# A change to a kernel

A Trainium2 kernel in raw Bass. Each change is traced through the code before it is run; then its result is given, and at the end why.

## The inputs

From the reference program:

~~~python
kernel_name = 'mk_cond_seq_d4_seqx_r4_28f910'
~~~

The reference program's inputs, by name, type and shape:

~~~text
x: float32 [64, 64, 512]
itok_B_1_2: int32 [64]
itok_B_17_1546: int32 [64]
_lenS: int32 [64]
L0_cond_W_down: float32 [3, 512, 256]
L0_cond_b_down: float32 [3, 256]
L0_cond_W_up: float32 [3, 256, 512]
L0_cond_b_up: float32 [3, 512]
L0_cond_gamma: float32 [3, 512]
L0_cond_beta: float32 [3, 512]
L1_cond_Wq: float32 [512, 512]
L1_cond_Wk: float32 [512, 512]
L1_cond_Wv: float32 [512, 512]
L1_cond_Wp: float32 [512, 512]
L1_cond_bp: float32 [512]
L1_cond_cW1: float32 [512, 2048]
L1_cond_cb1: float32 [2048]
L1_cond_cW2: float32 [2048, 512]
L1_cond_cb2: float32 [512]
L1_cond_mW1: float32 [1024, 2048]
L1_cond_mb1: float32 [2048]
L1_cond_mW2: float32 [2048, 512]
L1_cond_mb2: float32 [512]
L2_cond_W_down: float32 [3, 512, 256]
L2_cond_b_down: float32 [3, 256]
L2_cond_W_up: float32 [3, 256, 512]
L2_cond_b_up: float32 [3, 512]
L2_cond_gamma: float32 [3, 512]
L2_cond_beta: float32 [3, 512]
L3_cond_W_down: float32 [3, 512, 256]
L3_cond_b_down: float32 [3, 256]
L3_cond_W_up: float32 [3, 256, 512]
L3_cond_b_up: float32 [3, 512]
L3_cond_ln_w: float32 [3, 512]
L3_cond_ln_b: float32 [3, 512]
~~~

## The kernel

This version passes the check below. Parts that the changes do not touch are left out, as marked.

~~~python
from contextlib import ExitStack
import concourse.bass as bass
from concourse import mybir
F32 = mybir.dt.float32
F32R = mybir.dt.float32r
I32 = mybir.dt.int32
ALU = mybir.AluOpType
ACT = mybir.ActivationFunctionType
AX = mybir.AxisListType.X
P = 128
NSEQ = 64
LEN = 64
D = 512
KD = D // P
BN = 256
KB = BN // P
ROLES = 3
HID = 4 * D
CH = HID // D
GS = 8
NG = NSEQ // GS + ROLES - 1
SLOTS = NG * GS
GT = GS * LEN // P
# ... lines 24 to 26 left out
SBT = NSEQ * LEN // SB
TT = SBT // P
NH = SBT // 512
HT = TT // NH
# ... lines 31 to 33 left out
LN_EPS = 1e-5
SCALE = float(D) ** -0.5
WROW = KD * BN + KB * D + KB
def product(pe, out, terms):
    last = None
    for i, ((lh, ll), (rh, rl)) in enumerate(terms):
        pe.matmul(out, lh, rh, start=(i == 0), stop=False)
        pe.matmul(out, lh, rl, start=False, stop=False)
        last = pe.matmul(out, ll, rh, start=False, stop=(i == len(terms) - 1))
    return last
def route(nc, consts, roles, codes, cb2):
    tab_src, tab_dst, tab_row, target_bias, ident = consts
    with ExitStack() as ctx:
        def sb(name, shape, dt=F32):
            return ctx.enter_context(nc.sbuf_tensor(name, shape, dt))
        def sem(name):
            return ctx.enter_context(nc.semaphore(name))
# ... lines 51 to 55 left out
        before = sb("before", [NSEQ, NSEQ])
# ... lines 57 to 79 left out
        ps_slot = ctx.enter_context(nc.psum_tensor("ps_slot", [P, 512], F32))
# ... lines 81 to 87 left out
        def _(sp):
            sp.dma_start(role_i[:], roles).then_inc(small_in, 16)
            sp.dma_start(codes_i[:], codes.broadcast_to([P, NSEQ])).then_inc(small_in, 16)
            sp.dma_start(cb2_sb[:], cb2).then_inc(small_in, 16)
        @block.gpsimd
        def _(pool):
            pool.memset(ident[:], 0.0).then_inc(made, 1)
            pool.memset(before[:], 1.0).then_inc(made, 1)
# ... lines 96 to 114 left out
        def _(v):
# ... lines 116 to 130 left out
            step(v.tensor_scalar(up_i[:], ps_rank[:, ROLES:2 * ROLES], float(GS - 1), None, ALU.add))
# ... lines 132 to 134 left out
            step(v.tensor_tensor(base[:, 2:3], base[:, 1:2], up_r[:, 1:2], ALU.add))
            step(v.tensor_tensor(place[:], base[:], ps_rank[:, 0:ROLES], ALU.add))
            step(v.tensor_tensor(placed[:], place[:], onehot[:], ALU.mult))
            step(v.reduce_sum(slot[:], placed[:], axis=AX))
            step(v.tensor_scalar(off_slot[:], iota_slot[:], -1.0, seq_off[:], ALU.mult, ALU.add))
            step(v.scalar_tensor_tensor(out=at_slot[:], in0=iota_slot[:], scalar=slot[:], in1=off_slot[:],
                                        op0=ALU.is_equal, op1=ALU.mult))
            step(v.tensor_copy(at_row[:], at_slot[:].rearrange("b (s a) -> b s a", a=1)
                               .broadcast_to([NSEQ, SLOTS, SROWS])))
            assert steps[0] == 19
            step(v.tensor_scalar(past1[:], iota_grp[:], base[0:1, 1:2], None, ALU.is_ge))
            step(v.tensor_scalar(past2[:], iota_grp[:], base[0:1, 2:3], None, ALU.is_ge))
            step(v.tensor_tensor(role_at[:], past1[:], past2[:], ALU.add))
            for layer in range(3):
                step(v.tensor_scalar(tab_row[:, layer * NG:(layer + 1) * NG], role_at[:],
                                     float(ROLES * layer), None, ALU.add))
            v.wait_ge(slots, 1)
            step(v.scalar_tensor_tensor(out=rows[:], in0=ps_slot[:, 0:NG], scalar=float(SROWS),
                                        in1=slot_rows[:], op0=ALU.mult, op1=ALU.add))
            step(v.tensor_copy(tab_dst[:, NG:2 * NG], rows[:]))
            for half in range(2):
                step(v.tensor_scalar(tab_src[:, half * NG:(half + 1) * NG], rows[:], float(NROWS - 1), None, ALU.min))
            step(v.tensor_copy(tab_dst[:, 0:NG], rows[:]))
        @block.tensor
        def _(pe):
            pe.wait_ge(made, 11)
            pe.wait_ge(dve, 3)
            pe.matmul(ps_rank[:, 0:ROLES], before[:], onehot[:], start=True, stop=True)
            pe.matmul(ps_rank[:, ROLES:2 * ROLES], ones[:], onehot[:], start=True, stop=True)\
                .then_inc(ranks, 1)
            pe.wait_ge(dve, 19)
            for n in range(NG):
                last = pe.matmul(ps_slot[:, n:n + 1], at_row[:, n * GS:(n + 1) * GS, :].rearrange("b s r -> b (s r)"),
                                 ones[:, 0:1], start=True, stop=True)
            last.then_inc(slots, 1)
def ffn_layers(nc, tag, consts, layers, src, mid, dst, w_packed, rows_packed, w_raw, fold=None):
    tab_src, tab_dst, tab_row, _, ident = consts
    NL = len(layers)
    NJ = NG * NL
# ... lines 174 to 179 stand in the diff
        def sb(name, shape, dt=F32, at=None):
            size = 1
# ... lines 182 to 191 stand in the diff
            return ctx.enter_context(nc.semaphore(f"{tag}_{name}"))
        IN_SPARE = 5 if NL > 1 else 0
# ... lines 194 to 212 stand in the diff
        neg_mean = pair("neg_mean", [P, GT])
        power = sb("power", [P, GT])
        rstd = pair("rstd", [P, GT])
        shift = pair("shift", [P, GT])
        turned = [ctx.enter_context(nc.psum_tensor(f"{tag}_turned{i}", [P, HALF, KD * P], F32)) for i in range(2)]
        bank_D = [ctx.enter_context(nc.psum_tensor(f"{tag}_down{i}", [P, 512], F32)) for i in range(KB)]
        bank_U = [ctx.enter_context(nc.psum_tensor(f"{tag}_up{i}", [P, 512], F32)) for i in range(2)]
        x_in = [sem(f"x_in{u}") for u in range(2)]
# ... lines 221 to 226 stand in the diff
        rows_hi = sem("rows_hi")
        rows_lo = sem("rows_lo")
        row_ready = sem("row_ready")
        out_row_ready = sem("out_row_ready")
        const_ready = sem("const_ready")
        tr_done = sem("tr_done")
        xhi_done = sem("xhi_done")
        xlo_done = sem("xlo_done")
        wdhi_done = sem("wdhi_done")
        wdlo_done = sem("wdlo_done")
        wuhi_done = sem("wuhi_done")
        wulo_done = sem("wulo_done")
        down_done = sem("down_done")
        gelu_done = sem("gelu_done")
        hhi_done = sem("hhi_done")
        hlo_done = sem("hlo_done")
        up_done = sem("up_done")
        y_done = sem("y_done")
        bn_done = sem("bn_done")
        aggr_done = sem("aggr_done")
        moments_done = sem("moments_done")
        rstd_done = sem("rstd_done")
        norm_done = sem("norm_done")
        mul_done = sem("mul_done")
        add_done = sem("add_done")
# ... lines 252 to 291 stand in the diff
                if j < NG:
                    pe.wait_ge(x_in[j % 2], 16 * (j // 2 + 1))
                else:
                    pe.wait_ge(add_done, 2 * (j - NG) + 2)
                if j:
                    pe.wait_ge(xlo_done, 2 * j)
                for t in range(GT):
                    for k in range(KD):
                        last = pe.transpose(turned[t // HALF][:, t % HALF, k * P:(k + 1) * P],
                                            x[j % NX][:, t, k * P:(k + 1) * P], ident[:])
                    if t % HALF == HALF - 1:
                        last.then_inc(tr_done, 1)
            def down(j):
                u = j % 2
                pe.wait_ge(xlo_done, 2 * j + 2)
                pe.wait_ge(wdlo_done, j + 1)
                for m in range(KB):
                    if j:
                        pe.wait_ge(hlo_done, KB * (j - 1) + m + 1)
                    ms = slice(m * P, (m + 1) * P)
# ... lines 312 to 337 stand in the diff
                left, right = pairs[f]
                pe.wait_ge(fold_in[f], 32)
                for m in tiles:
                    if f:
                        pe.wait_ge(raw_in[0], 16 // KD * (m + 1))
                    for k in range(KD):
                        last = pe.matmul(turned[m // HALF][:, m % HALF, :], left[:, k * D + m * P:k * D + (m + 1) * P],
                                         right[:, k * D:(k + 1) * D], start=(k == 0), stop=(k == KD - 1))
                    last.then_inc(fold_mm, 1)
# ... lines 347 to 362 stand in the diff
            def split_down(j):
                u = j % 2
# ... lines 365 to 394 stand in the diff
                for m in range(KD):
                    act.wait_ge(fold_mm, KD * f + m + 1)
                    act.activation(w_raw[f][:, m * D:(m + 1) * D], turned[m // HALF][:, m % HALF, :], ACT.Copy)\
                       .then_inc(fold[3][f], 16 // KD)
            split_down(0)
# ... lines 400 to 434 stand in the diff
                v.tensor_tensor(xT_lo[:, :, cs].rearrange("p k (i t) -> p i k t", i=HALF),
                                turned[i][:].rearrange("p i (k t) -> p i k t", k=KD),
                                xT_hi[:, :, cs].bitcast(F32).rearrange("p k (i t) -> p i k t", i=HALF),
                                ALU.subtract).then_inc(xlo_done, 1)
            def hidden_lo(j, m):
                v.wait_ge(hhi_done, KB * j + m + 1)
                v.tensor_tensor(h_lo[j % 2][:, m, :], bank_D[m][:], h_hi[j % 2][:, m, :].bitcast(F32),
                                ALU.subtract).then_inc(hlo_done, 1)
            def residual(j, t):
                v.wait_ge(up_done, GT * j + t + 1)
                v.tensor_tensor(x[j % NX][:, t, :], bank_U[t % 2][:], x[j % NX][:, t, :], ALU.add).then_inc(y_done, 1)
            def statistics(j, t):
                v.wait_ge(y_done, GT * j + t + 1)
                v.bn_stats(stats[:, t, :], x[j % NX][:, t, :]).then_inc(bn_done, 1)
            def aggregate(j):
                u = j % 2
                for t in range(GT):
                    v.wait_ge(bn_done, GT * j + t + 1)
                    v.bn_aggr(mean_var[:, t, :], stats[:, t, :]).then_inc(aggr_done, 1)
                if j >= 2:
                    v.wait_ge(rstd_done, 2 * (j - 2) + 2)
# ... lines 456 to 481 stand in the diff
                    residual(j - 1, 3)
# ... lines 483 to 525 stand in the diff
                    pool.wait_ge(stored[j % 2], 16 * ((j - NX) // 2 + 1))
                pool.wait_ge(row_ready, j + 1)
                pool.indirect_dma_start(out=x[j % NX][:].rearrange("p t n -> p (t n)"), out_offset=None, in_=src,
                                        in_offset=bass.IndirectOffsetOnAxis(ap=src_row[j][:], axis=0))\
# ... lines 530 to 538 stand in the diff
                pool.indirect_dma_start(out=dst, out_offset=bass.IndirectOffsetOnAxis(ap=dst_row[g][:], axis=0),
# ... lines 540 to 567 stand in the diff
def core_layer(nc, consts, early, units_a, units_b, units_c, fold_m, fold_v, bias_cols, src, dst):
    _, _, _, target_bias, ident = consts
    w_rows, first_c, places, raw_in = early
    w_raw = [w[:, 0:KD * D] for w in w_rows]
    NA, NBU, NC = 2 * CH + 1, 2 * CH + 1, CH
    TILES = KD * NH
    HTILES = 2 * CH * TILES
    with ExitStack() as ctx:
        place = [nc.sbuf_base]
        def sb(name, shape, dt=F32, at=None):
            size = 1
            for x in shape[1:]:
                size *= x
            if at is None:
                unit = 512 if 4 * size >= 2048 else 32
                at = (place[0] + unit - 1) // unit * unit
                place[0] = at + 4 * size
                where[name] = at
            return nc.alloc_sbuf_tensor_at(name, shape, dt, offset=at)
        where = {}
        def sem(name):
            return ctx.enter_context(nc.semaphore(name))
        x_tok = sb("x_tok", [P, TT, D])
        base = x_tok[:].rearrange("p t n -> p (t n)")
        cms = base.rearrange("p (k n) -> p k n", k=KD)
        acc = sb("acc", [P, KD, SBT])
        xc_hi = sb("xc_hi", [P, KD, SBT], F32R)
        xc_lo = sb("xc_lo", [P, KD, SBT], F32R)
        o_hi = sb("o_hi", [P, KD, SBT], F32R, at=places["o_hi"])
        o_lo = sb("o_lo", [P, KD, SBT], F32R, at=places["o_lo"])
        h_hi = sb("h_hi", [P, KD, SBT], F32R)
        h_lo = sb("h_lo", [P, KD, SBT], F32R)
        a_hi = h_hi[:].rearrange("p k n -> p (k n)")[:, 0:KD * 512].rearrange("p (k n) -> p k n", k=KD)
        a_lo = h_lo[:].rearrange("p k n -> p (k n)")[:, 0:KD * 512].rearrange("p (k n) -> p k n", k=KD)
        yT = sb("yT", [P, KD, 512], at=where["h_hi"] + 4 * KD * 512)
        stage = sb("stage", [P, TT, D], at=where["h_lo"])
        w_hi = {s: sb(f"w_hi{s}", [P, KD, D], F32R) for s in "ABC"}
        w_lo = {s: sb(f"w_lo{s}", [P, KD, D], F32R, at=places["first_c"] if s == "C" else None) for s in "ABC"}
        g = [sb(f"g{i}", [P, 512]) for i in range(2)]
# ... lines 607 to 612 left out
        bias = sb("bias_cols", [P, 2 * HID // P + 2 * KD])
        cb1, mb1 = bias[:, 0:HID // P], bias[:, HID // P:2 * HID // P]
        bp, mb2 = bias[:, 2 * HID // P:2 * HID // P + KD], bias[:, 2 * HID // P + KD:]
        bank = [ctx.enter_context(nc.psum_tensor(f"bank{i}", [P, 512], F32)) for i in range(8)]
        x_in = [sem(f"x_in{i}") for i in range(XP)]
        bias_in = sem("bias_in")
# ... lines 619 to 621 left out
        tr_done = sem("tr_done")
        xraw_done = sem("xraw_done")
        xhi_done = sem("xhi_done")
        xlo_done = sem("xlo_done")
# ... lines 626 to 645 left out
        gelu_done = sem("gelu_done")
        hhi_done = sem("hhi_done")
# ... lines 648 to 657 left out
        def settled(eng):
            eng.sem_inc(met, 1)
# ... lines 660 to 663 left out
        def _(sp):
            def load_a(s, k, unit):
                sp.wait_ge(lo_done["A"], NA * s + k)
                sp.dma_start(w_raw[0], unit).then_inc(raw_in[0], 16)
            def load_bc(s, before_b, before_c, unit):
                sp.wait_ge(lo_done["B"], NBU * s + before_b)
                settled(sp)
                sp.wait_ge(lo_done["C"], NC * s + before_c)
                sp.dma_start(w_raw[1], unit).then_inc(raw_in[1], 16)
# ... lines 673 to 676 left out
            sp.dma_start(bias[:], bias_cols).then_inc(bias_in, 16)
            load_x(0)
            for i, to in enumerate((fold_m, fold_v)):
                sp.wait_ge(raw_in[i], 16)
                sp.dma_start(to, w_raw[i]).then_inc(fold_stored, 16)
            sp.wait_ge(fold_stored, 32)
            def super_block(s, more):
# ... lines 684 to 688 left out
                for c in range(CH):
# ... lines 690 to 692 left out
                    if more and c == 0:
                        sp.wait_ge(sum_ready, TILES * s + TILES)
                        load_x(s + 1)
                for t in range(TT):
                    sp.wait_ge(fin_done, TT * s + TT + t + 1)
                    sp.dma_start(dst[bass.ds(s * SBT + t * P, P), :], stage[:, t, :]).then_inc(stored[t % 2], 16)
                for i in range(2):
                    sp.wait_ge(stored[i], 8 * TT * s + 8 * TT)
# ... lines 701 to 705 left out
        def _(pe):
# ... lines 707 to 710 left out
            def super_block(s):
                for t in range(TT):
# ... lines 713 to 715 left out
                    for k in range(KD):
                        last = pe.transpose(bank[t][:, k * P:(k + 1) * P], x_tok[:, t, k * P:(k + 1) * P], ident[:])
                    last.then_inc(tr_done, 1)
                def query(n):
                    pe.wait_ge(xlo_done, TT * s + HT * (n + 1))
                    for m in range(KD):
                        product(pe, bank[m][:], unit_terms("A", m, xc_hi, xc_lo, n)).then_inc(y_mm, 1)
                def scores(n):
                    pe.wait_ge(y_done, TILES * s + KD * (n + 1))
                    if n == 0:
                        pe.wait_ge(xlo_done, TT * s + HT + 1)
                    for i in range(HT):
                        t = HT * n + i
                        for k in range(KD):
                            last = pe.matmul(bank[4 + n][:, i * P:(i + 1) * P], yT[:, k, i * P:(i + 1) * P],
                                             acc[:, k, t * P:(t + 1) * P], start=(k == 0), stop=(k == KD - 1))
                    last.then_inc(s_mm, 1)
                def turn_probs(n):
                    pe.wait_ge(probs_done, 2 * NH * s + 2 * (n + 1))
                    for i in range(HT):
                        last = pe.transpose(bank[6 + n][:, i * P:(i + 1) * P], probs[:, i, :], ident[:])
                    last.then_inc(pt_mm, 1)
                def attend(n):
                    pe.wait_ge(pt_done, NH * s + n + 1)
                    for i in range(HT):
                        for k in range(KD):
                            last = pe.matmul(bank[i][:, k * P:(k + 1) * P], x_tok[:, HT * n + i, k * P:(k + 1) * P],
                                             probsT[:, i, :], start=True, stop=True)
                        last.then_inc(av_mm, 1)
# ... lines 745 to 765 left out
                def hidden(c, q, units):
                    n, j = q % NH, q // NH
                    if q >= 4:
                        pe.wait_ge(gelu_done, HTILES * s + TILES * c + q - 3)
                    product(pe, bank[q % 4][:], units(j, n)).then_inc(hid_mm, 1)
                def out_tiles(c, slot_b):
                    pe.wait_ge(lo_done["B"], slot_b)
                    for n in range(NH):
                        pe.wait_ge(hlo_done, HTILES * s + TILES * c + TILES - NH + 1 + n)
                        for m in range(KD):
# ... lines 776 to 778 left out
                            product(pe, bank[4 + r % 4][:], unit_terms("B", m, h_hi, h_lo, n)).then_inc(out_mm, 1)
# ... lines 780 to 786 left out
                with pe.Fori(0, CH) as c:
# ... lines 788 to 795 left out
                    for q in range(4):
# ... lines 797 to 799 left out
                        for i, ((lh, ll), (rh, rl)) in enumerate(unit_terms("C", j, xc_hi, xc_lo, n)):
                            pe.matmul(bank[q][:], lh, rh, start=False, stop=False)
                            pe.matmul(bank[q][:], lh, rl, start=False, stop=False)
                            last = pe.matmul(bank[q][:], ll, rh, start=False, stop=(i == KD - 1))
                        last.then_inc(hid_mm, 1)
# ... lines 805 to 808 left out
                for t in range(TT):
                    if t % HT == 0:
                        pe.wait_ge(acc_done, HTILES * (s + 1) - TILES + KD * (t // HT + 1))
                    for m in range(KD):
                        last = pe.transpose(bank[t][:, m * P:(m + 1) * P], acc[:, m, t * P:(t + 1) * P], ident[:])
                    last.then_inc(fin_mm, 1)
# ... lines 815 to 817 left out
        def _(act):
            def split(slot, n_raw, raw=None):
                i = 0 if slot == "A" else 1
                act.wait_ge(raw_in[i], 16 * n_raw)
                act.activation(w_hi[slot][:].rearrange("p k n -> p (k n)"), w_raw[i] if raw is None else raw, ACT.Copy).then_inc(hi_done[slot], 1)
            def super_block(s):
                nb = (NBU + NC) * s
                for t in range(TT):
                    act.wait_ge(tr_done, TT * s + t + 1)
                    tile = bank[t][:].rearrange("p (k t) -> p k t", k=KD)
                    act.activation(acc[:, :, t * P:(t + 1) * P], tile, ACT.Copy).then_inc(xraw_done, 1)
                    act.activation(xc_hi[:, :, t * P:(t + 1) * P], tile, ACT.Copy).then_inc(xhi_done, 1)
                def query(n):
                    for m in range(KD):
                        act.wait_ge(y_mm, TILES * s + KD * n + m + 1)
                        act.activation(yT[:, m, :], bank[m][:], ACT.Copy).then_inc(y_done, 1)
# ... lines 834 to 836 left out
                def turned(n):
                    act.wait_ge(pt_mm, NH * s + n + 1)
                    act.activation(probsT[:].rearrange("p i t -> p (i t)"), bank[6 + n][:], ACT.Copy).then_inc(pt_done, 1)
                def attended(n):
                    for i in range(HT):
                        act.wait_ge(av_mm, TT * s + HT * n + i + 1)
                        act.activation(a_hi[:, :, i * P:(i + 1) * P], bank[i][:].rearrange("p (k t) -> p k t", k=KD),
                                       ACT.Copy).then_inc(ahi_done, 1)
                def output(n):
                    for m in range(KD):
                        act.wait_ge(o_mm, TILES * s + KD * n + m + 1)
                        act.activation(o_hi[:, m, cols(n)], bank[4 + 2 * (m % 2)][:], ACT.Identity,
                                       bias=bp[:, m:m + 1]).then_inc(ohi_done, 1)
# ... lines 850 to 861 left out
                def chunk(c, bias_at):
                    for q in range(TILES):
                        n, j = q % NH, q // NH
                        at = HTILES * s + TILES * c + q + 1
                        act.wait_ge(hid_mm, at)
                        if q >= 2:
                            act.wait_ge(hlo_done, at - 2)
                        settled(act)
                        act.activation(g[q % 2][:], bank[q % 4][:], ACT.Gelu,
                                       bias=bias_at(j)).then_inc(gelu_done, 1)
                        act.wait_ge(gelu_done, at)
                        act.activation(h_hi[:, j, cols(n)], g[q % 2][:], ACT.Copy).then_inc(hhi_done, 1)
# ... lines 874 to 878 left out
                for r in range(TILES):
                    n, m = r // KD, r % KD
                    act.wait_ge(acc_done, HTILES * s + TILES * (CH - 1) + r + 1)
                    act.activation(xc_hi[:, m, cols(n)], cms[:, m, cols(n)], ACT.Copy).then_inc(chi_done, 1)
# ... lines 883 to 888 left out
            act.wait_ge(bias_in, 16)
# ... lines 890 to 895 left out
        def _(v):
            def split(slot, n, raw=None):
                i = 0 if slot == "A" else 1
                v.wait_ge(hi_done[slot], n)
                v.tensor_tensor(w_lo[slot][:].rearrange("p k n -> p (k n)"), w_raw[i] if raw is None else raw,
                                w_hi[slot][:].bitcast(F32).rearrange("p k n -> p (k n)"), ALU.subtract).then_inc(lo_done[slot], 1)
            def super_block(s):
                for t in range(TT):
                    v.wait_ge(xhi_done, TT * s + t + 1)
                    v.tensor_tensor(xc_lo[:, :, t * P:(t + 1) * P], bank[t][:].rearrange("p (k t) -> p k t", k=KD),
                                    xc_hi[:, :, t * P:(t + 1) * P].bitcast(F32), ALU.subtract).then_inc(xlo_done, 1)
                def softmax(n):
                    v.wait_ge(s_mm, NH * s + n + 1)
                    at = NH * s + n
# ... lines 910 to 929 left out
                def attended(n):
                    for i in range(HT):
                        v.wait_ge(ahi_done, TT * s + HT * n + i + 1)
                        cs = slice(i * P, (i + 1) * P)
# ... lines 934 to 949 left out
                def hidden_lo(c):
                    for q in range(TILES):
                        n, j = q % NH, q // NH
                        v.wait_ge(hhi_done, HTILES * s + TILES * c + q + 1)
                        v.tensor_tensor(h_lo[:, j, cols(n)], g[q % 2][:], h_hi[:, j, cols(n)].bitcast(F32),
                                        ALU.subtract).then_inc(hlo_done, 1)
# ... lines 956 to 1013 left out
def build(nc, x, roles, codes, cb2, wqT, wkT, wvT, wp, w_packed, rows_packed,
# ... lines 1015 to 1022 left out
    with ExitStack() as ctx:
        def sb(name, shape, dt=F32):
            return ctx.enter_context(nc.sbuf_tensor(name, shape, dt))
        consts = (sb("tab_src", [P, 2 * NG], I32), sb("tab_dst", [P, 2 * NG], I32), sb("tab_row", [1, 3 * NG], I32),
                  sb("target_bias", [P, KD, NSEQ]), sb("ident", [P, P]))
        route(nc, consts, roles, codes, cb2)
        w_raw = [sb(f"w_raw{i}", [P, WROW]) for i in range(2)]
# ... lines 1030 to 1034 left out
        raw_in = [ctx.enter_context(nc.semaphore(f"raw_in{i}")) for i in range(2)]
        fold_in = [ctx.enter_context(nc.semaphore(f"fold_in{i}")) for i in range(2)]
# ... lines 1037 to 1039 left out
        ffn_layers(nc, "first", consts, (0,), x, None, x1, w_packed, rows_packed, w_raw,
                   fold=(loads, ((factors[0], factors[1]), (factors[2], factors[3])), fold_in, raw_in))
# ... lines 1042 to 1044 left out
def kernel(x, itok_B_1_2, itok_B_17_1546, _lenS,
# ... lines 1046 to 1061 left out
    w_packed = np.concatenate([packed_linear(w_down), packed_linear(w_up),
# ... lines 1063 to 1089 left out
~~~

## The check

Each version is built for the chip and then run in the instruction-level simulator with its race detector on. The run must end, and the outputs must be finite and agree with the reference within bounds. A version can fail by a data race, a semaphore race, a deadlock, NaN or inf, wrong values, a read of memory that it has not written, or a refusal by the build. The simulator fills memory that was never written with NaN and refuses most reads of bytes that still belong to an earlier tile.

## Change 1, to the kernel above

~~~diff
--- before.py
+++ after.py
@@ -174,6 +174,7 @@
     NX = NG if NL > 1 else 6
     NB = ROLES * NL
     HALF = GT // 2
+    DOWN = KD * BN
     with ExitStack() as ctx:
         spare = nc.sbuf_base - 4 * (5 * KD * D + 8)
         place = [(nc.sbuf_base + 127) // 128 * 128]
@@ -182,10 +183,12 @@
             for n in shape[1:]:
                 size *= n
             if at is None:
-                unit = 512 if 4 * size >= 512 else 32
+                unit = 512 if 4 * size >= 512 else 16
                 at = (place[0] + unit - 1) // unit * unit
                 place[0] = at + 4 * size
+            where[name] = at
             return nc.alloc_sbuf_tensor_at(f"{tag}_{name}", shape, dt, offset=at)
+        where = {}
         def pair(name, shape, dt=F32):
             return [sb(f"{name}{u}", shape, dt) for u in range(2)]
         def sem(name):
@@ -194,19 +197,22 @@
         x = [sb(f"x{i}", [P, GT, D], at=spare + 4 * GT * D * i if i < IN_SPARE else None) for i in range(NX)]
         xT_hi = sb("xT_hi", [P, KD, 512], F32R)
         xT_lo = sb("xT_lo", [P, KD, 512], F32R)
+        raw_rows = sb("raw_rows", [P, NB * D], at=where["xT_hi"])
         wd_hi = pair("wd_hi", [P, KD, BN], F32R)
         wd_lo = pair("wd_lo", [P, KD, BN], F32R)
-        wu_hi = pair("wu_hi", [P, KB, D], F32R)
-        wu_lo = pair("wu_lo", [P, KB, D], F32R)
+        wu_hi = sb("wu_hi", [P, NB, KB, D], F32R)
+        wu_lo = sb("wu_lo", [P, NB, KB, D], F32R)
         h_hi = pair("h_hi", [P, KB, 512], F32R)
         h_lo = pair("h_lo", [P, KB, 512], F32R)
-        gain = pair("gain", [P, 2, D])
+        if NL > 1:
+            gain = [w[:, DOWN:DOWN + 2 * D].rearrange("p (a n) -> p a n", a=2) for w in w_raw]
+        else:
+            gain = [g[:] for g in pair("gain", [P, 2, D])]
         up_rows = sb("up_rows", [P, NB * D], F32R)
-        raw_rows = sb("raw_rows", [P, NB * D])
         pick = sb("pick", [P, P], F32R)
         src_row = [sb(f"src_row{g}", [P, 1], I32) for g in range(NG)]
         dst_row = [sb(f"dst_row{g}", [P, 1], I32) for g in range(NG)]
-        bias_down = pair("bias_down", [P, KB])
+        bias_down = sb("bias_down", [P, NB, KB])
         stats = sb("stats", [P, GT, 6])
         mean_var = sb("mean_var", [P, GT, 2])
         var_eps = pair("var_eps", [P, GT])
@@ -221,6 +227,8 @@
         stored = [sem(f"stored{u}") for u in range(2)]
         w_in = [sem(f"w_in{u}") for u in range(2)]
         gain_in = [sem(f"gain_in{u}") for u in range(2)]
+        wu_in = sem("wu_in")
+        bias_in = sem("bias_in")
         rows_in = sem("rows_in")
         pick_made = sem("pick_made")
         rows_zeroed = sem("rows_zeroed")
@@ -252,40 +260,53 @@
         last_mul = sem("last_mul")
         last_add = sem("last_add")
         fold_mm = sem("fold_mm")
+        def row_of(eng, j):
+            at = layers[j // NG] * NG + j % NG
+            return eng.value_load(tab_row[0:1, at:at + 1], min_val=0, max_val=3 * ROLES - 1)
+        def own_row(eng, j):
+            at = layers[j // NG] * NG + j % NG
+            low = ROLES * (layers[j // NG])
+            return eng.value_load(tab_row[0:1, at:at + 1], min_val=low, max_val=low + ROLES - 1) - layers[0] * ROLES
         block = ctx.enter_context(nc.Block())
         @block.sync
         def _(sp):
-            def row_of(j):
-                at = layers[j // NG] * NG + j % NG
-                return sp.value_load(tab_row[0:1, at:at + 1], min_val=0, max_val=3 * ROLES - 1)
-            def load_weights(j):
+            def load_down(j):
                 if j >= 2:
-                    sp.wait_ge(wdhi_done, 2 * (j - 2) + 2)
+                    sp.wait_ge(wdhi_done, j - 1)
                     sp.wait_ge(wdlo_done, j - 1)
-                    sp.wait_ge(wulo_done, j - 1)
-                sp.dma_start(w_raw[j % 2][:], w_packed[bass.ds(row_of(j), 1)].rearrange("a p n -> (a p) n"))\
+                sp.dma_start(w_raw[j % 2][:, 0:DOWN],
+                             w_packed[bass.ds(row_of(sp, j), 1), :, 0:DOWN].rearrange("a p n -> (a p) n"))\
                   .then_inc(w_in[j % 2], 16)
+            def load_up(r):
+                sp.dma_start(wu_lo[:, r].bitcast(F32).rearrange("p k n -> p (k n)"),
+                             w_packed[layers[0] * ROLES + r, :, DOWN:DOWN + KB * D]).then_inc(wu_in, 16)
             def load_gain(j):
                 if j >= 2:
                     sp.wait_ge(add_done, 2 * (j - 2) + 2)
-                sp.dma_start(gain[j % 2][:].rearrange("p a n -> p (a n)"),
-                             rows_packed[bass.ds(row_of(j), 1), 1:3, :].rearrange("r a n -> r (a n)").broadcast_to([P, 2 * D]))\
+                sp.dma_start(gain[j % 2].rearrange("p a n -> p (a n)"),
+                             rows_packed[bass.ds(row_of(sp, j), 1), 1:3, :].rearrange("r a n -> r (a n)").broadcast_to([P, 2 * D]))\
                   .then_inc(gain_in[j % 2], 16)
-            load_weights(0)
+            load_down(0)
+            sp.dma_start(bias_down[:], w_packed[layers[0] * ROLES:layers[0] * ROLES + NB, :, DOWN + KB * D:WROW]
+                         .rearrange("r p n -> p r n")).then_inc(bias_in, 16)
             sp.wait_ge(rows_zeroed, 1)
             for p in (0, 32):
                 sp.dma_start(raw_rows[p:p + 1, :].rearrange("p (r n) -> p r n", r=NB),
                              rows_packed[layers[0] * ROLES:layers[0] * ROLES + NB, 0:1, :].rearrange("r a n -> a r n"))\
                   .then_inc(rows_in, 16)
-            load_weights(1)
+            for r in range(ROLES):
+                load_up(r)
+            load_down(1)
             ahead = (1, 2, 3, NJ - 2, NJ - 1)
             for j in range(NJ):
                 if j + 2 < NJ:
-                    load_weights(j + 2)
+                    load_down(j + 2)
                 load_gain(j)
                 if fold and j in ahead:
                     to, of, loaded = fold[0][ahead.index(j)]
                     sp.dma_start(to, of).then_inc(loaded, 16)
+                if NL > 1 and j < ROLES:
+                    load_up(ROLES + j)
         @block.tensor
         def _(pe):
             def transposes(j):
@@ -312,26 +333,27 @@
                     product(pe, bank_D[m][:], [((wd_hi[u][:, k, ms], wd_lo[u][:, k, ms]),
                                                 (xT_hi[:, k, :], xT_lo[:, k, :])) for k in range(KD)])\
                         .then_inc(down_done, 1)
-            def up(j):
+            def up(j, tiles, row):
                 u = j % 2
-                at = layers[j // NG] * NG + j % NG
-                row = pe.value_load(tab_row[0:1, at:at + 1], min_val=layers[0] * ROLES, max_val=layers[0] * ROLES + NB - 1)
-                own = up_rows[:, bass.ds(row * D - layers[0] * ROLES * D, D)]
+                own = up_rows[:, bass.ds(row * D, D)]
+                hi = [wu_hi[:, bass.ds(row, 1), k, :].rearrange("p a n -> p (a n)") for k in range(KB)]
+                lo = [wu_lo[:, bass.ds(row, 1), k, :].rearrange("p a n -> p (a n)") for k in range(KB)]
                 pe.wait_ge(hlo_done, KB * j + KB)
-                pe.wait_ge(wulo_done, j + 1)
                 if j == 0:
+                    pe.wait_ge(wulo_done, ROLES)
                     pe.wait_ge(rows_lo, 1)
                     pe.wait_ge(pick_made, 2)
-                for t in range(GT):
+                if NL > 1 and j == NG:
+                    pe.wait_ge(wulo_done, NB)
+                for t in tiles:
                     if j or t >= 2:
                         pe.wait_ge(y_done, GT * j + t - 1)
                     ts = slice(t * P, (t + 1) * P)
                     pe.matmul(bank_U[t % 2][:], pick[:], own, start=True, stop=False)
                     for k in range(KB):
-                        pe.matmul(bank_U[t % 2][:], h_hi[u][:, k, ts], wu_hi[u][:, k, :], start=False, stop=False)
-                        pe.matmul(bank_U[t % 2][:], h_hi[u][:, k, ts], wu_lo[u][:, k, :], start=False, stop=False)
-                        last = pe.matmul(bank_U[t % 2][:], h_lo[u][:, k, ts], wu_hi[u][:, k, :],
-                                         start=False, stop=(k == KB - 1))
+                        pe.matmul(bank_U[t % 2][:], h_hi[u][:, k, ts], hi[k], start=False, stop=False)
+                        pe.matmul(bank_U[t % 2][:], h_hi[u][:, k, ts], lo[k], start=False, stop=False)
+                        last = pe.matmul(bank_U[t % 2][:], h_lo[u][:, k, ts], hi[k], start=False, stop=(k == KB - 1))
                     last.then_inc(up_done, 1)
             def fold_tiles(f, tiles):
                 _, pairs, fold_in, raw_in = fold
@@ -347,16 +369,19 @@
             transposes(0)
             for j in range(NJ):
                 down(j)
+                if j:
+                    row = own_row(pe, j - 1)
+                    up(j - 1, range(1), row)
                 if j + 1 < NJ:
                     transposes(j + 1)
                 elif fold:
+                    pe.wait_ge(xlo_done, 2 * NJ)
                     fold_tiles(0, range(KD // 2))
                 if j:
-                    up(j - 1)
-                if fold and j == NJ - 1:
-                    fold_tiles(0, range(KD // 2, KD))
-            up(NJ - 1)
+                    up(j - 1, range(1, GT), row)
+            up(NJ - 1, range(GT), own_row(pe, NJ - 1))
             if fold:
+                fold_tiles(0, range(KD // 2, KD))
                 fold_tiles(1, range(KD))
         @block.scalar
         def _(act):
@@ -365,30 +390,29 @@
                 act.wait_ge(w_in[u], 16 * (j // 2 + 1))
                 if j >= 2:
                     act.wait_ge(down_done, KB * (j - 2) + KB)
-                act.activation(wd_hi[u][:].rearrange("p k n -> p (k n)"), w_raw[u][:, 0:KD * BN], ACT.Copy).then_inc(wdhi_done, 1)
-                act.activation(bias_down[u][:], w_raw[u][:, KD * BN + KB * D:WROW], ACT.Copy).then_inc(wdhi_done, 1)
-            def split_up(j):
-                u = j % 2
-                if j >= 2:
+                act.activation(wd_hi[u][:].rearrange("p k n -> p (k n)"), w_raw[u][:, 0:DOWN], ACT.Copy).then_inc(wdhi_done, 1)
+            def split_up(r):
+                act.wait_ge(wu_in, 16 * ROLES * (r // ROLES + 1))
+                act.activation(wu_hi[:, r].rearrange("p k n -> p (k n)"),
+                               wu_lo[:, r].bitcast(F32).rearrange("p k n -> p (k n)"), ACT.Copy).then_inc(wuhi_done, 1)
+            def transposed_hi(j, i):
+                act.wait_ge(tr_done, 2 * j + i + 1)
+                if j:
+                    act.wait_ge(down_done, KB * (j - 1) + KB)
+                cs = slice(i * HALF * P, (i + 1) * HALF * P)
+                act.activation(xT_hi[:, :, cs].rearrange("p k (i t) -> p i k t", i=HALF),
+                               turned[i][:].rearrange("p i (k t) -> p i k t", k=KD), ACT.Copy).then_inc(xhi_done, 1)
+            def gelu(j, m, row):
+                act.wait_ge(down_done, KB * j + m + 1)
+                act.activation(bank_D[m][:], bank_D[m][:], ACT.Gelu,
+                               bias=bias_down[:, bass.ds(row, 1), m:m + 1].rearrange("p a b -> p (a b)")).then_inc(gelu_done, 1)
+                if j >= 2 and m == 0:
                     act.wait_ge(up_done, GT * (j - 2) + GT)
-                act.activation(wu_hi[u][:].rearrange("p k n -> p (k n)"),
-                               w_raw[u][:, KD * BN:KD * BN + KB * D], ACT.Copy).then_inc(wuhi_done, 1)
-            def transposed_hi(j):
-                for i in range(2):
-                    act.wait_ge(tr_done, 2 * j + i + 1)
-                    cs = slice(i * HALF * P, (i + 1) * HALF * P)
-                    act.activation(xT_hi[:, :, cs].rearrange("p k (i t) -> p i k t", i=HALF),
-                                   turned[i][:].rearrange("p i (k t) -> p i k t", k=KD), ACT.Copy).then_inc(xhi_done, 1)
-            def gelu(j):
-                act.wait_ge(wdhi_done, 2 * j + 2)
-                for m in range(KB):
-                    act.wait_ge(down_done, KB * j + m + 1)
-                    act.activation(bank_D[m][:], bank_D[m][:], ACT.Gelu, bias=bias_down[j % 2][:, m:m + 1]).then_inc(gelu_done, 1)
-                    act.wait_ge(gelu_done, KB * j + m + 1)
-                    act.activation(h_hi[j % 2][:, m, :], bank_D[m][:], ACT.Copy).then_inc(hhi_done, 1)
-            def norm(j):
+                act.wait_ge(gelu_done, KB * j + m + 1)
+                act.activation(h_hi[j % 2][:, m, :], bank_D[m][:], ACT.Copy).then_inc(hhi_done, 1)
+            def norm(j, tiles):
                 act.wait_ge(rstd_done, 2 * j + 2)
-                for t in range(GT):
+                for t in tiles:
                     act.activation(x[j % NX][:, t, :], x[j % NX][:, t, :], ACT.Identity,
                                    scale=rstd[j % 2][:, t:t + 1], bias=shift[j % 2][:, t:t + 1]).then_inc(norm_done, 1)
             def folded(f):
@@ -400,35 +424,46 @@
             act.wait_ge(rows_in, 32)
             act.wait_ge(rows_zeroed, 2)
             act.activation(up_rows[0:64, :], raw_rows[0:64, :], ACT.Copy).then_inc(rows_hi, 1)
-            transposed_hi(0)
+            for r in range(ROLES):
+                split_up(r)
+            split_down(1)
+            act.wait_ge(rows_lo, 1)
+            act.wait_ge(bias_in, 16)
+            for i in range(2):
+                transposed_hi(0, i)
             for j in range(NJ):
-                split_up(j)
-                gelu(j)
+                row = own_row(act, j)
+                for m in range(KB):
+                    gelu(j, m, row)
+                if j >= 2:
+                    norm(j - 2, range(HALF))
                 if j + 1 < NJ:
-                    split_down(j + 1)
-                    transposed_hi(j + 1)
+                    for i in range(2):
+                        transposed_hi(j + 1, i)
                 if j >= 2:
-                    norm(j - 2)
-            norm(NJ - 2)
+                    norm(j - 2, range(HALF, GT))
+                if j + 2 < NJ:
+                    split_down(j + 2)
+                if NL > 1 and 2 <= j < 2 + ROLES:
+                    split_up(ROLES + j - 2)
+            norm(NJ - 2, range(GT))
             if fold:
                 act.wait_ge(wdlo_done, NJ)
-                act.wait_ge(wulo_done, NJ)
                 folded(0)
-            norm(NJ - 1)
+            norm(NJ - 1, range(GT))
             if fold:
                 folded(1)
         @block.vector
         def _(v):
             def split_down(j):
                 u = j % 2
-                v.wait_ge(wdhi_done, 2 * j + 1)
-                v.tensor_tensor(wd_lo[u][:].rearrange("p k n -> p (k n)"), w_raw[u][:, 0:KD * BN],
+                v.wait_ge(wdhi_done, j + 1)
+                v.tensor_tensor(wd_lo[u][:].rearrange("p k n -> p (k n)"), w_raw[u][:, 0:DOWN],
                                 wd_hi[u][:].bitcast(F32).rearrange("p k n -> p (k n)"), ALU.subtract).then_inc(wdlo_done, 1)
-            def split_up(j):
-                u = j % 2
-                v.wait_ge(wuhi_done, j + 1)
-                v.tensor_tensor(wu_lo[u][:].rearrange("p k n -> p (k n)"), w_raw[u][:, KD * BN:KD * BN + KB * D],
-                                wu_hi[u][:].bitcast(F32).rearrange("p k n -> p (k n)"), ALU.subtract).then_inc(wulo_done, 1)
+            def split_up(r):
+                v.wait_ge(wuhi_done, r + 1)
+                v.tensor_tensor(wu_lo[:, r].rearrange("p k n -> p (k n)"), wu_lo[:, r].bitcast(F32).rearrange("p k n -> p (k n)"),
+                                wu_hi[:, r].bitcast(F32).rearrange("p k n -> p (k n)"), ALU.subtract).then_inc(wulo_done, 1)
             def transposed_lo(j, i):
                 v.wait_ge(xhi_done, 2 * j + i + 1)
                 cs = slice(i * HALF * P, (i + 1) * HALF * P)
@@ -456,26 +491,36 @@
                 v.wait_ge(aggr_done, GT * j + GT)
                 v.tensor_scalar(var_eps[u][:], mean_var[:, :, 1], LN_EPS, None, ALU.add).then_inc(moments_done, 1)
                 v.tensor_scalar(neg_mean[u][:], mean_var[:, :, 0], -1.0, None, ALU.mult).then_inc(moments_done, 1)
+            def gain_shift(j, tiles, before):
+                v.wait_ge(gain_in[j % 2], 16 * (j // 2 + 1))
+                for i, t in enumerate(tiles):
+                    v.wait_ge(norm_done, GT * j + t + 1)
+                    v.tensor_tensor(x[j % NX][:, t, :], x[j % NX][:, t, :], gain[j % 2][:, 0, :], ALU.mult).then_inc(last_mul, 1)
+                for i, t in enumerate(tiles):
+                    v.wait_ge(last_mul, before + i + 1)
+                    v.tensor_tensor(x[j % NX][:, t, :], x[j % NX][:, t, :], gain[j % 2][:, 1, :], ALU.add).then_inc(last_add, 1)
             split_down(0)
             v.wait_ge(rows_hi, 1)
             v.tensor_tensor(up_rows[32:33, :], raw_rows[32:33, :], up_rows[32:33, :].bitcast(F32), ALU.subtract)\
              .then_inc(rows_lo, 1)
+            for r in range(ROLES):
+                split_up(r)
             for i in range(2):
                 transposed_lo(0, i)
             for j in range(NJ):
-                split_up(j)
-                hidden_lo(j, 0)
                 if j + 1 < NJ:
                     split_down(j + 1)
-                hidden_lo(j, 1)
+                for m in range(KB):
+                    hidden_lo(j, m)
+                if j:
+                    residual(j - 1, 0)
                 if j + 1 < NJ:
                     transposed_lo(j + 1, 0)
                 if j:
-                    residual(j - 1, 0)
+                    residual(j - 1, 1)
                 if j + 1 < NJ:
                     transposed_lo(j + 1, 1)
                 if j:
-                    residual(j - 1, 1)
                     statistics(j - 1, 0)
                     residual(j - 1, 2)
                     statistics(j - 1, 1)
@@ -483,43 +528,39 @@
                     statistics(j - 1, 2)
                     statistics(j - 1, 3)
                     aggregate(j - 1)
+                if NL > 1 and 2 <= j < 2 + ROLES:
+                    split_up(ROLES + j - 2)
             j = NJ - 1
             for t in range(GT):
                 residual(j, t)
                 statistics(j, t)
             aggregate(j)
-            v.wait_ge(gain_in[j % 2], 16 * (j // 2 + 1))
-            for t in range(GT):
-                v.wait_ge(norm_done, GT * j + t + 1)
-                v.tensor_tensor(x[j % NX][:, t, :], x[j % NX][:, t, :], gain[j % 2][:, 0, :], ALU.mult).then_inc(last_mul, 1)
-                if t:
-                    v.wait_ge(last_mul, t)
-                    v.tensor_tensor(x[j % NX][:, t - 1, :], x[j % NX][:, t - 1, :], gain[j % 2][:, 1, :], ALU.add).then_inc(last_add, 1)
-            v.wait_ge(last_mul, GT)
-            v.tensor_tensor(x[j % NX][:, GT - 1, :], x[j % NX][:, GT - 1, :], gain[j % 2][:, 1, :], ALU.add).then_inc(last_add, 1)
+            gain_shift(j - 1, range(HALF), 0)
+            gain_shift(j, range(GT), HALF)
         @block.gpsimd
         def _(pool):
             def rstd_shift(j):
                 u = j % 2
                 pool.wait_ge(moments_done, 2 * j + 2)
+                if j >= 2:
+                    pool.wait_ge(norm_done, GT * (j - 2) + GT)
                 pool.tensor_tensor(rstd[u][:], var_eps[u][:], power[:], ALU.pow).then_inc(rstd_done, 1)
                 pool.wait_ge(rstd_done, 2 * j + 1)
                 pool.tensor_tensor(shift[u][:], neg_mean[u][:], rstd[u][:], ALU.mult).then_inc(rstd_done, 1)
-            def gain_shift(j):
+            def gain_shift(j, halves):
                 u = j % 2
                 pool.wait_ge(gain_in[u], 16 * (j // 2 + 1))
-                for i in range(2):
+                for i in halves:
                     ts = slice(i * HALF, (i + 1) * HALF)
                     pool.wait_ge(norm_done, GT * j + (i + 1) * HALF)
                     pool.tensor_tensor(x[j % NX][:, ts, :], x[j % NX][:, ts, :],
                                        gain[u][:, 0:1, :].broadcast_to([P, HALF, D]), ALU.mult).then_inc(mul_done, 1)
-                for i in range(2):
+                for n, i in enumerate(halves):
                     ts = slice(i * HALF, (i + 1) * HALF)
-                    pool.wait_ge(mul_done, 2 * j + i + 1)
+                    pool.wait_ge(mul_done, 2 * j + n + 1)
                     pool.tensor_tensor(x[j % NX][:, ts, :], x[j % NX][:, ts, :],
                                        gain[u][:, 1:2, :].broadcast_to([P, HALF, D]), ALU.add).then_inc(add_done, 1)
             def gather(j):
-                pool.tensor_copy(src_row[j][:], tab_src[:, j:j + 1]).then_inc(row_ready, 1)
                 if j >= 2:
                     pool.wait_ge(tr_done, 2 * (j - 2) + 2)
                 if j >= NX:
@@ -530,9 +571,11 @@
                     .then_inc(x_in[j % 2], 16)
             def scatter(j):
                 g = j % NG
-                pool.tensor_copy(dst_row[g][:], tab_dst[:, NG + g:NG + g + 1]).then_inc(out_row_ready, 1)
                 if j == NJ - 1:
-                    pool.wait_ge(last_add, GT)
+                    pool.wait_ge(last_add, HALF + GT)
+                elif j == NJ - 2:
+                    pool.wait_ge(last_add, HALF)
+                    pool.wait_ge(add_done, 2 * j + 1)
                 else:
                     pool.wait_ge(add_done, 2 * j + 2)
                 pool.wait_ge(out_row_ready, g + 1)
@@ -540,28 +583,35 @@
                                         in_=x[j % NX][:].rearrange("p t n -> p (t n)"), in_offset=None)\
                     .then_inc(stored[g % 2], 16)
             pool.memset(raw_rows[:], 0.0).then_inc(rows_zeroed, 1)
+            for j in range(2):
+                pool.tensor_copy(src_row[j][:], tab_src[:, j:j + 1]).then_inc(row_ready, 1)
+                gather(j)
             pool.memset(up_rows[:].bitcast(F32), 0.0).then_inc(rows_zeroed, 1)
-            pool.wait_ge(rows_zeroed, 2)
-            gather(0)
-            gather(1)
             pool.memset(power[:], -0.5).then_inc(const_ready, 1)
             pool.memset(pick[:].bitcast(F32), 0.0).then_inc(const_ready, 1)
             pool.wait_ge(const_ready, 2)
             for i, p in enumerate((0, 32)):
                 pool.memset(pick[p:p + 1, :].bitcast(F32), 1.0).then_inc(pick_made, 1)
                 pool.wait_ge(pick_made, i + 1)
+            for j in range(2, NG):
+                pool.tensor_copy(src_row[j][:], tab_src[:, j:j + 1]).then_inc(row_ready, 1)
+            for g in range(NG):
+                pool.tensor_copy(dst_row[g][:], tab_dst[:, NG + g:NG + g + 1]).then_inc(out_row_ready, 1)
             for j in range(NJ):
                 if j + 2 < NG:
                     gather(j + 2)
                 if j >= 2:
                     rstd_shift(j - 2)
-                    gain_shift(j - 2)
-                    if j - 2 >= NJ - NG:
-                        scatter(j - 2)
+                if j >= 3:
+                    gain_shift(j - 3, range(2))
+                    if j - 3 >= NJ - NG:
+                        scatter(j - 3)
+            gain_shift(NJ - 3, range(2))
+            scatter(NJ - 3)
             rstd_shift(NJ - 2)
-            gain_shift(NJ - 2)
+            rstd_shift(NJ - 1)
+            gain_shift(NJ - 2, range(1, 2))
             scatter(NJ - 2)
-            rstd_shift(NJ - 1)
             scatter(NJ - 1)
             for u in range(2):
                 pool.wait_ge(stored[u], 16 * (NG // 2))
~~~

### Trace

1. The hunks, in order.
- `DOWN = KD * BN` = 1024. Small allocations align to 16 bytes, and `where` records offsets.
- `raw_rows` moves onto `xT_hi`. `wu_hi`/`wu_lo` become one buffer over NB rows. `gain` lies in `w_raw` when NL > 1. `bias_down` spans NB rows.
- New semaphores `wu_in` and `bias_in`; helpers `row_of` and `own_row`.
- SP: `load_down`, `load_up` and `load_gain`, with a bias DMA.
- PE: `up` split around `transposes`; fold tiles moved.
- ACT: splits, `transposed_hi`, `gelu` and `norm` re-ordered.
- DVE: `split_up(r)` in place, residual order, and a tail for the last two groups.
- Pool: gathers earlier, gain work one trip later, new tail.

2. Sizes. GS=8, GT=4, NG=10. The printed call has layers `(0,)`: NL=1, NJ=10, NX=6, NB=3. The branches for NL > 1 serve a call whose line is left out. `tab_row` has three layers, so two layers remain: NL=2, NJ=20, NB=6.

3. Does everything fit at NL=2? In bytes: x 5·8192=40960, xT 16384, wd 16384, wu 49152, h 16384, `up_rows` 12288, `pick` 512, about 640 small. Total about 152700. The base must hold consts near 1.9 KB, `w_raw` 16.4 KB and the 40992 spare, about 59.4 KB. The sum is near 212100 against about 208 KiB (212992). The base allocations are partly left out, so this is tight but no overflow is shown.

4. Does `raw_rows` collide with `xT_hi`? At NL=2 it is 12 KiB and also covers half of `xT_lo`. ACT reads it, then DVE reads row 32 and increments `rows_lo`. ACT has `act.wait_ge(rows_lo, 1)` before `transposed_hi(0)`, and `transposed_lo` waits on `xhi_done`. Both writers follow both readers.

5. `wd` reuse. `load_down(2)` waits `wdhi_done >= 1` and `wdlo_done >= 1`, the two readers of `w_raw[0]`. The bias copy that gave the second increment is gone, and DVE now waits `j + 1`, so the counts agree. `split_down(j+2)` waits `down_done` 2j+2 before writing `wd_hi`; DVE inherits that through `wdhi_done`.

6. `xT_hi` reuse. ACT waits `down_done, KB * (j - 1) + KB` before overwriting. `h_hi[j%2]` is guarded by `up_done` 4(j-2)+4, placed before the copy. The gelu before it touches only `bank_D`, which PE rewrites only after `hlo_done`.

7. PE order. In trip j, `up(j-1, range(1))` needs `y_done` 4(j-1)-1, from DVE trip j-1. `transposes(j+1)` needs `xlo_done` 2j+2, also from DVE trip j-1. `up` at t=3 needs residual(j-1,1), which stands behind `transposed_lo(j+1,0)`; its transposes were issued before. No cycle. Fold tiles 0 and 1 write `turned[0]` after `xlo_done` 2·NJ.

8. `rstd` reuse. Gain work moved a trip later, but `gain_shift(j - 2)` still runs before `rstd_shift(j)`, so its implied norm wait for group j - 2 stays. `pool.wait_ge(norm_done, GT * (j - 2) + GT)` repeats it inside `rstd_shift`.

9. Tail. Pool adds reach 2(NJ-2) after group NJ-3, then one for the second half of NJ-2: 2j+1 with j=NJ-2, as the scatter expects. DVE gives `last_add` 2, then 6 = HALF+GT. Both match.

10. Gather against scatter at NL=1. `gather(6)` in trip 4 waits `stored[0] >= 16`; `scatter(0)` was issued in trip 3 and `scatter(2)` not yet. `gather(8)` in trip 6 waits 32 with scatters 0 and 2 issued. Sound.

11. `split_up` data. The DMA fills `wu_lo[:, r]`, ACT reads it into `wu_hi`, and DVE overwrites it after `wuhi_done >= r + 1`. PE waits `wulo_done` 3, and 6 at j = NG. `own_row` gives 0..2, then 3..5, inside NB=6.

12. Does `wu_in` count unambiguously? `act.wait_ge(wu_in, 16 * ROLES * (r // ROLES + 1))` asks 48 for r=0..2. At NL=1 only three DMAs increment it, so 48 means all three landed.

13. At NL=2 SP also issues `load_up(ROLES + j)` for j=0,1,2 on the same semaphore. SP's sequence is `load_up(0..2)`, `load_down(1)`, then trip 0: `load_down(2)`, `load_gain(0)`, `load_up(3)`. Which waits stand before `load_up(3)`? `load_down(2)` waits `wdhi_done >= 1` and `wdlo_done >= 1`; `load_gain(0)` waits on nothing. ACT makes `wdhi_done` 1 in `split_down(0)`, before its wait on `wu_in`. DVE makes `wdlo_done` 1 first in its program. Neither implies that ACT passed 48, nor that the first three DMAs landed.

14. Is there cover through the queue? The Trainium skill's DMA page says completion is not FIFO per issuing engine, and that two in-flight DMAs sharing a semaphore can fill each other's count. With 47 increments from rows 0..2, one from row 3 meets 48. `split_up(0)` could then read `wu_lo` before a share has landed. No line closes this.

15. The second threshold, 96, is the sum of all six, so it is unambiguous. It also does not hang: `load_up(5)` follows `load_gain(2)`, which needs `add_done` 2 from pool trip 3. That rests on ACT's `norm(0)` in trip 2, ahead of `split_up(3)`, and on `aggregate(1)`, ahead of DVE's own `split_up(3)`.

16. Other shared counts: `rows_in` waits for its full 32, `bias_in` has one DMA, and `gain_in` and `w_in` alternate by parity with reuse waits. Only `wu_in` is open.

17. Weighing: the first call appears clean. In the two-layer call, ACT's wait for 48 can be met by `load_up(3)`, on every schedule an unordered increment. The data race behind it is a consequence. Doubt remains over the left-out call, the tight space, and how strictly two DMAs of one queue are judged. The forecast is a semaphore race on `wu_in`.

Verdict before the run: it fails with a semaphore race (chance of passing: 34 in 100).

### Result

The version was refused by the build.

~~~text
AssertionError: SBUF tensor first_src_row1_198 offset=214032 not aligned to 32
  line 1137, in kernel: build(nc, **args, out=out)
  line 1090, in build: ffn_layers(nc, "first", consts, (0,), x, None, x1, w_packed, rows_packed, w_raw,
  line 213, in ffn_layers: src_row = [sb(f"src_row{g}", [P, 1], I32) for g in range(NG)]
  line 190, in sb: return nc.alloc_sbuf_tensor_at(f"{tag}_{name}", shape, dt, offset=at)
~~~

## Trying a fix

The build refuses `first_src_row1` at 214032, which is 16 above the 32-byte multiple 214016. `src_row0`, a `[P, 1]` I32 tile, starts there, and the changed `else 16` advances by only 16. Restoring `else 32` would align them, but small tiles then take more room. At NL=2, 20 index tiles take 640 bytes, `bias_down` 64, `stats` 96, `mean_var` 32 and nine `[P, GT]` tiles 288: 1120 against 640 before. Counting back from 214016, the large tiles start at 76288; a likely equal base puts the second call's small tiles at 228352, 1024 below 224 KiB. One tile for the nine lowers 1120 to 992. Steps 13 and 14 also hold: `load_up(3)` can feed the wait for 48, so SP must first wait for the three earlier loads.

~~~diff
--- before.py
+++ after.py
@@ -184,5 +184,5 @@
                 size *= n
             if at is None:
-                unit = 512 if 4 * size >= 512 else 16
+                unit = 512 if 4 * size >= 512 else 32
                 at = (place[0] + unit - 1) // unit * unit
                 place[0] = at + 4 * size
@@ -216,9 +216,8 @@
         stats = sb("stats", [P, GT, 6])
         mean_var = sb("mean_var", [P, GT, 2])
-        var_eps = pair("var_eps", [P, GT])
-        neg_mean = pair("neg_mean", [P, GT])
-        power = sb("power", [P, GT])
-        rstd = pair("rstd", [P, GT])
-        shift = pair("shift", [P, GT])
+        small = sb("small", [P, 9 * GT])
+        parts = [small[:, i * GT:(i + 1) * GT] for i in range(9)]
+        var_eps, neg_mean, rstd, shift = parts[0:2], parts[2:4], parts[4:6], parts[6:8]
+        power = parts[8]
         turned = [ctx.enter_context(nc.psum_tensor(f"{tag}_turned{i}", [P, HALF, KD * P], F32)) for i in range(2)]
         bank_D = [ctx.enter_context(nc.psum_tensor(f"{tag}_down{i}", [P, 512], F32)) for i in range(KB)]
@@ -307,4 +306,6 @@
                     sp.dma_start(to, of).then_inc(loaded, 16)
                 if NL > 1 and j < ROLES:
+                    if j == 0:
+                        sp.wait_ge(wu_in, 16 * ROLES)
                     load_up(ROLES + j)
         @block.tensor
~~~

Every small tile now starts at a 32-byte multiple, and the nine statistics views keep disjoint columns. The likely NL=2 end is 229344, only 32 bytes below 229376, so the left-out base is the main risk. The added SP wait orders all later `wu_in` increments after the counted 48, and the loads it awaits are already issued, so it cannot hang. A hidden race in the reordered groups remains possible, but passing is more likely than not. Chance of passing: 70 in 100.

The patched version passed the check.

The run confirms that the build accepts the patched version and that the check passes; it was not run on a chip. The patch cures the refusal. Neither `small` nor the SP wait was tested alone, and the two-layer base is a guess, so "likely NL=2 end is 229344" should read 229328, without the last tile's padding. "SP must first wait" is one remedy; a second semaphore would do. SP's run-ahead past the first three loads is given up.

## Why change 1 failed

`alloc_sbuf_tensor_at`, as this kernel calls it, demands offsets that are multiples of 32; this rule comes from the build's message. Before the change, `else 32` in `sb` rounded every automatically placed small tensor up to such a multiple, however few bytes the one before it took. Tensors of 512 bytes or more were, and still are, rounded to 512.

On a chip. The build refuses this version, so no program exists and nothing reaches a chip.

The trace in hindsight. Step 1 noted "Small allocations align to 16 bytes", and no later step tested it. The original `else 32`, and `src_row` tensors of 4 bytes one after another, showed that offsets off a multiple of 32 would now arise; the rule itself is not printed before the message.

Step 3 summed only the two-layer call and took a base near 59.4 KB and a limit of 212992. The first call's printed sizes, counted back from the message, put its large tensors at 76288. The message complains of alignment, not of space. Step 17's "the first call appears clean" was false, since the build stopped there.

The `wu_in` suspicion of steps 13 and 14 is supported by the printed waits, but no run showed it: the build stopped the first version, and the patched version already had the SP wait. Step 17's "on every schedule" holds for the missing order only; the increment need not arrive early.

To carry over. When a change edits the rounding unit of a hand-written SBUF allocator, compute the first few offsets after the smallest tensor and test each against the builder's 32-byte alignment, in every call of the function.
